# A change to a kernel

A Trainium2 kernel in raw Bass. Each change is traced through the code before it is run; then its result is given, and at the end why.

## The inputs

The reference program's inputs, by name, type and shape:

~~~text
L0_attn_x: float32 [2, 1024, 512]
L0_attn_wq: float32 [512, 4096]
L0_attn_wk: float32 [512, 1024]
L0_attn_wv: float32 [512, 1024]
L0_attn_wo: float32 [4096, 512]
L0_ffn_w12: float32 [1024, 512]
L0_ffn_b12: float32 [1024]
L0_ffn_w3: float32 [512, 512]
L0_ffn_b3: float32 [512]
L0_c: float32 [2, 512]
L0_wmod: float32 [512, 3072]
~~~

## The kernel

This version passes the check below. Parts that the changes do not touch are left out, as marked.

~~~python
from contextlib import ExitStack
import concourse.bass as bass
from concourse import mybir
P = 128
F32 = mybir.dt.float32
F32R = mybir.dt.float32r
U8 = mybir.dt.uint8
ALU = mybir.AluOpType
ACT = mybir.ActivationFunctionType
AX = mybir.AxisListType
EPS = 1e-5
MIN_GATE = 0.25
LOWEST = -3.4028234663852886e38
class Frame:
# ... lines 15 to 19 left out
    def wait(self, sem, per, k):
        if self.regs is None:
            if per * self.s + k > 0:
                self.eng.wait_ge(sem, per * self.s + k)
# ... lines 24 to 28 left out
        self.eng.wait_ge(sem, reg)
# ... lines 30 to 35 left out
def adaln_block(nc, x, wq, wk, wv, wo, w12, b12, w3, b3, cond, wmod, cos, sin, x1_spill, out):
    B, SEQ, D = x.shape
    DH = cos.shape[0]
    NKV = wk.shape[1] // DH
    G = wq.shape[1] // DH // NKV
    M = w3.shape[0]
    KT = D // P
    NT = SEQ // P
# ... lines 44 to 48 left out
    with ExitStack() as ctx:
        def sb(name, shape, dt):
            return ctx.enter_context(nc.sbuf_tensor(name, shape, dt))
        def sem(name):
            return ctx.enter_context(nc.semaphore(name))
# ... lines 54 to 60 left out
        wp = sb("wp", [P, 2, 6, 512], F32R)
# ... lines 62 to 66 left out
        bc = sbr("bc", [P, 3, B, D], F32)
        st = sb("st", [P, 5, 512], F32)
# ... lines 69 to 82 left out
        half = sb("half", [P, 1], F32)
        stat = sb("stat", [P, 2, 6], F32)
        hstat = sb("hstat", [P, 6], F32)
        hmv = sb("hmv", [P, 4], F32)
        mv = sb("mv", [P, 2, 4], F32)
        mx = sb("mx", [P, 2, G], F32)
        nb = sb("nb", [P, 2, G], F32)
        sums = sb("sums", [P, 2, G], F32)
        rs = sb("rs", [P, 2, G], F32)
        wm = [over(f"wm{i}", r, o, [P, KT, 512], F32) for i, (r, o) in enumerate(
            [("qT0", 0), ("qT0", 8192), ("y", 0), ("qT1", 0), ("qT1", 8192), ("y", 8192)])]
        grow = over("grow", "oT", 0, [B, 2, D], F32)
        crow = over("crow", "pT", 0, [B, 2, D], F32)
        gmag = over("gmag", "pm", 0, [B, D], F32)
        sel = over("sel", "xh", 0, [B, B, P], F32)
        c8 = over("c8", "pm", 7168, [B * KT, P], F32)
        hx = over("hx", "bc", 4096, [P, D], F32)
        hm = over("hm", "bc", 6144, [P, D], F32)
        hs = over("hs", "bc", 8192, [P, 2, KT, P], F32R)
        h_dram = [nc.dram_tensor(f"h_dram{i}", (P, 2, KT, SEQ), F32, kind="Internal").ap() for i in range(B)]
        g_dram = nc.dram_tensor("g_dram", (1, 2 * B * D), F32, kind="Internal").ap()
        x1a = over("x1a", "tab", 0, [P, CH, D], F32)
        x1b = over("x1b", "pm", 0, [P, CH, D], F32)
        pS = ctx.enter_context(nc.psum_tensor("pS", [P, 1024], F32))
        pTr, pAv, pOp, pXx, pP0, pP1 = (ctx.enter_context(nc.psum_tensor(n, [P, 512], F32))
                                        for n in ("pTr", "pAv", "pOp", "pXx", "pP0", "pP1"))
        pP = [pP0, pP1]
        s_const, s_tab, s_b3, s_c = sem("s_const"), sem("s_tab"), sem("s_b3"), sem("s_c")
        s_wm = [sem(f"s_wm{i}") for i in range(6)]
        s_cT, s_cact, s_cdve, s_row, s_rowc, s_mod, s_modT, s_gdve, s_gate, s_bc = (sem(n) for n in (
            "s_cT", "s_cact", "s_cdve", "s_row", "s_rowc", "s_mod", "s_modT", "s_gdve", "s_gate", "s_bc"))
        (u_scores, u_fill, u_merge, u_max, u_nbias, u_exp, u_rsum, u_norm, u_trans, u_phi, u_plo, u_mask, u_av,
         u_ohi, u_olo, u_op, u_y) = (sem(n) for n in (
             "u_scores", "u_fill", "u_merge", "u_max", "u_nbias", "u_exp", "u_rsum", "u_norm", "u_trans", "u_phi",
             "u_plo", "u_mask", "u_av", "u_ohi", "u_olo", "u_op", "u_y"))
        j_pe, j_act, j_done = sem("j_pe"), sem("j_act"), sem("j_done")
        v_turn, v_half = sem("v_turn"), sem("v_half")
        r_cos, r_sin, r_sum, r_hi = sem("r_cos"), sem("r_sin"), sem("r_sum"), sem("r_hi")
        w_in = [sem(f"w_in{i}") for i in range(5)]
        w_hi, w_lo = sem("w_hi"), sem("w_lo")
        x_in = [sem(f"x_in{i}") for i in range(2)]
        l_stat, l_var, l_rstd, l_norm, l_hi = (sem(n) for n in ("l_stat", "l_var", "l_rstd", "l_norm", "l_hi"))
        h_in, h_stat, h_var, h_rstd, h_norm, h_tr, h_act, h_hi, h_lo, h_store = (sem(n) for n in (
            "h_in", "h_stat", "h_var", "h_rstd", "h_norm", "h_tr", "h_act", "h_hi", "h_lo", "h_store"))
        h_ld = [sem(f"h_ld{i}") for i in range(2)]
        g_in = sem("g_in")
# ... lines 129 to 136 stand in the diff
        gate_banks = [pAv[:], pOp[:], pXx[:], pAv[:]]
        def window(a, hp):
            return 512 * a + 256 * hp
        def halves(first, step, width):
            return bass.AP(pS, first, [[1024, P], [512 + step, 2], [256, 2], [1, width]])
        def blocks(q, part):
            return q[:, part].rearrange("p h q -> p (h q)").rearrange("p (t h q) -> p t h q", t=2 * CH, h=G)
        block = ctx.enter_context(nc.Block())
        SLOT = {"K": 0, "Q0": 1, "Q1": 2, "Q2": 3, "Q3": 4, "V": 5}
        JOBS_OF_U = [("K", "Q0"), ("Q1",), ("Q2", "Q3"), ("V",)]
        PER_J, PER_U, PER_W, PER_R, PER_V = 12, NT, 10, 10, 2
        JB = 14
        def batch_of(s0):
            return s0 // NKV
        LN0, LN_TILES = 14, 8
        FFN_JOB = JB + PER_J * STEPS - 6
        xseq = [("ln", t) for t in range(NT)] + [("fin", t) for t in range(B * NT)]
        xpos = {e: i for i, e in enumerate(xseq)}
        def x_arrived(eng, e):
            i = xpos[e]
            eng.wait_ge(x_in[i % 2], 16 * (i // 2 + 1))
        def ln_job(L):
            if L < 4:
                return L
            if L < 8:
                return 6 + L
            return FFN_JOB + 12 + L - NT
        def ln_src(L):
            if L < NT:
                return xin[:, xpos[("ln", L)] % 2, :]
            return x1_tile(L)
        def x1_tile(t):
            if t < 4:
                return x1a[:, t, :]
            if t < 8:
                return x1b[:, t - 4, :]
            return y[:, t - 8, :]
        def ln_dst(L, part):
            if L < NT:
                return hT[:, part, :, L * P:(L + 1) * P]
            return qT[(L // 4) % 2][:, part, :, (L % 4) * P:(L % 4 + 1) * P]
        def weight_pieces(u):
            if u == 2:
                return [(6 + h, (wos[:, 0, h], wos[:, 1, h])) for h in range(G)]
            slots = {3: (0, 1, 2), 4: (3, 4), 5: (5,)}[u]
            return [(10 + i, (wp[:, 0, i, :], wp[:, 1, i, :])) for i in slots]
        @block.tensor
        def _(pe):
            def mm3(o, hi_l, lo_l, hi_r, lo_r, start, stop):
                nc.tensor.matmul(o, hi_l, hi_r, start=start, stop=False, skip_group_check=True)
                nc.tensor.matmul(o, hi_l, lo_r, start=False, stop=False, skip_group_check=True)
                return nc.tensor.matmul(o, lo_l, hi_r, start=False, stop=stop, skip_group_check=True)
            def trans(f, u):
# ... lines 190 to 192 left out
                for i in range(G):
                    last = nc.tensor.transpose(
                        pTr[:].rearrange("p (h a q) -> p a h q", h=G, a=2)[:, i // 2, 2 * (i % 2):2 * (i % 2) + 2, :],
                        pr[:, u % 2, i, :], ident[:].rearrange("p (h q) -> p h q", h=2))
                last.then_inc(u_trans, 1)
            def scores(f, u, b):
# ... lines 199 to 202 left out
                for a in range(2):
                    lo = 0 if t else P - 64 * a
                    ks = slice(t * P - P + 64 * a + lo, t * P + 64 * a + 64)
                    for hp in range(2):
# ... lines 207 to 209 left out
                        last = mm3(pS[:, at + lo:at + 192], q_hi, q_lo, kv[:, 0, 0, ks], kv[:, 1, 0, ks], True, True)
                last.then_inc(u_scores, 1)
            def p_times_v(f, u, b):
# ... lines 213 to 215 left out
                for own in ((1, 0) if t else (0,)):
                    tt = t - own
                    v_hi, v_lo = (kv[:, i, 1, tt * P:(tt + 1) * P] for i in range(2))
                    last = mm3(pAv[:], v_hi, v_lo, pm[:, own, 0].rearrange("p h q -> p (h q)"),
                               pm[:, own, 1].rearrange("p h q -> p (h q)"), own == 1 or t == 0, own == 0)
                last.then_inc(u_av, 1)
            def out_proj(f, u):
# ... lines 223 to 225 left out
                for h in range(G):
                    last = mm3(pOp[:], oT[:, 0, h], oT[:, 1, h], wos[:, 0, h], wos[:, 1, h], h == 0, h == G - 1)
                last.then_inc(u_op, 1)
# ... lines 229 to 234 left out
            def project(f, name, ch, j, w, r=None):
# ... lines 236 to 239 left out
                for k in range(KT):
                    last = mm3(o[:], wp[:, 0, i, k * P:(k + 1) * P], wp[:, 1, i, k * P:(k + 1) * P],
                               hT[:, 0, k, ch * CT:(ch + 1) * CT], hT[:, 1, k, ch * CT:(ch + 1) * CT],
                               k == 0, k == KT - 1)
                last.then_inc(j_pe, 1)
            def turn_v(f, j):
                f.wait(j_act, PER_J, j + 1)
                f.wait(j_done, PER_J, j - 5)
                for t in range(CH):
                    last = nc.tensor.transpose(pXx[:, t * P:(t + 1) * P], rB[:, j % 3, t * P:(t + 1) * P], ident[:])
                last.then_inc(v_turn, 1)
            def ln_transpose(L):
# ... lines 252 to 255 left out
                for k in range(KT):
                    last = nc.tensor.transpose(pP[j % 2][:, k * P:(k + 1) * P], xh[:, L % 2, k * P:(k + 1) * P],
                                               ident[:])
                last.then_inc(j_pe, 1)
            def weight_transpose(i):
                j = FFN_JOB + i
                W = 10 * STEPS + i
                bank_free(Frame(pe, 0), 0, j)
                pe.wait_ge(w_in[W % 5], 16 * (W // 5 + 1))
                for k in range(KT):
                    last = nc.tensor.transpose(pP[j % 2][:, k * P:(k + 1) * P], st[:, W % 5, k * P:(k + 1) * P],
                                               ident[:])
                last.then_inc(j_pe, 1)
            def side_transpose(f):
                f.wait(h_norm, 1, 1)
                f.wait(j_done, PER_J, JB + 6)
                for k in range(KT):
                    last = nc.tensor.transpose(pXx[:, k * P:(k + 1) * P], hx[:, k * P:(k + 1) * P], ident[:])
                last.then_inc(h_tr, 1)
# ... lines 275 to 302 left out
            def mod_row(r):
# ... lines 304 to 307 left out
                for k in range(KT):
                    last = nc.tensor.matmul(row_banks[r], csil[:, k, :], wm[w][:, k, :],
                                            start=(k == 0), stop=(k == KT - 1))
                last.then_inc(s_row, 1)
            def mod_columns(kind, copied):
                for i in range(2):
                    pe.wait_ge(s_rowc, copied + i)
                    for k in range(KT):
                        at = 8 * (kind + i) + 2 * k
                        last = nc.tensor.transpose(pXx[:, at:at + B], crow[:, i, k * P:(k + 1) * P], ident[0:B, 0:B])
                last.then_inc(s_mod, 1)
            pe.wait_ge(s_const, 5)
            pe.wait_ge(s_c, 16)
            nc.tensor.transpose(pXx[:, 0:B * KT], c8[:], ident[0:B * KT, 0:B * KT]).then_inc(s_cT, 1)
# ... lines 322 to 375 left out
                        unit_step(f, u, b, lambda: slot_jobs(f, u, b), lambda: slot_late(f, u, b))
                f = Frame(pe, s0 + NKV - 1)
                for u in range(2, NT):
                    def jobs():
                        if b == 0 or u < CH:
                            if u == CH:
                                pe.wait_ge(h_ld[0], 16)
                            slot_jobs(f, u, b)
                        else:
                            for i in (0, 1):
                                weight_pair(u, i)
                    def late():
                        if b == 0 or u < CH:
                            slot_late(f, u, b)
                        else:
                            for i in (2, 3):
                                weight_pair(u, i)
                            if u == 5:
                                side_transpose(f)
                    unit_step(f, u, b, jobs, late)
            def ff_up(i, between=lambda: None):
                c, mp = i // 4, i % 4
                if mp == 0 and c < 2:
                    pe.wait_ge(h_ld[c], 32 + 16 * c)
                elif mp == 0:
                    pe.wait_ge(j_done, ln_job(4 * c + 3) + 1)
                if i >= 2:
                    pe.wait_ge(f_silu, i - 1)
                    pe.wait_ge(f_x4, i - 1)
                banks = [pS[:, 0:512], pS[:, 512:1024]] if i % 2 == 0 else [pTr[:], pAv[:]]
                q = qT[c % 2]
                for part in range(2):
                    m = mp + 4 * part
                    for k in range(KT):
                        last = mm3(banks[part], hT[:, 0, k, m * P:(m + 1) * P], hT[:, 1, k, m * P:(m + 1) * P],
                                   q[:, 0, k, :], q[:, 1, k, :], k == 0, k == KT - 1)
                    if part == 0:
                        between()
                last.then_inc(f_pe, 1)
            def x4_of(c):
                return wos if c % 2 == 0 else kv[:].rearrange("p i a (m t) -> p i (a m) t", m=2)
            def ff_down(i):
                c, t = i // 4, i % 4
                pe.wait_ge(f_lo, 4 * c + 4)
                if i >= 2:
# ... lines 421 to 432 stand in the diff
            trans(fl, -1)
            pe.wait_ge(u_exp, PER_U * STEPS)
            ff_up(0)
            out_proj(fl, -2)
            p_times_v(fl, -1, 1)
            def last_unit():
                out_proj(fl, -1)
                pe.wait_ge(u_olo, PER_U * STEPS)
            pe.wait_ge(u_plo, PER_U * STEPS)
            ff_up(1, last_unit)
            ff_up(2)
            ff_up(3)
            for i in range(4, 16):
                if i < 12:
                    ln_transpose(4 + i)
                ff_up(i)
                ff_down(i - 4)
            for i in range(12, 16):
                ff_down(i)
        @block.scalar
        def _(act):
            def split_weight(f, dst, W, slot):
                f.wait(w_in[slot], 32, 16 * (W // 5 + 1))
                nc.scalar.copy(dst, st[:, slot, :]).then_inc(w_hi, 1)
            def result_hi(f, u):
                f.wait(u_av, PER_U, u + 1)
                nc.scalar.copy(oT[:, 0].rearrange("p h q -> p (h q)"), pAv[:]).then_inc(u_ohi, 1)
            def p_hi(f, u):
                f.wait(u_trans, PER_U, u + 1)
                f.wait(u_mask, PER_U, u)
                nc.scalar.copy(pT[:, 0].rearrange("p h q -> p (h q)"), pTr[:]).then_inc(u_phi, 1)
            def exps(f, u):
                f.wait(u_nbias, PER_U, u + 1)
                f.wait(u_trans, PER_U, u - 1)
                for i in range(G):
                    at = window(i // 2, i % 2) + 64 * (i // 2)
                    last = nc.scalar.activation(pr[:, u % 2, i, :], pS[:, at:at + P], ACT.Exp,
                                                bias=nb[:, u % 2, i:i + 1], scale=SCALE,
                                                accum_out=sums[:, u % 2, i:i + 1])
                last.then_inc(u_exp, 1)
            def swap(f, j):
                f.wait(j_pe, PER_J, j + 1)
                f.wait(j_done, PER_J, j - 2)
                r = j % 3
                nc.scalar.copy(rB[0:64, r, :], pP[j % 2][64:128, :])
# ... lines 478 to 490 left out
            def v_hi(f, ch, v):
                f.wait(v_turn, PER_V, v)
                nc.scalar.copy(kv[:, 0, 1, ch * CT:(ch + 1) * CT], pXx[:]).then_inc(v_half, 1)
# ... lines 494 to 511 left out
            def ln_act(L):
# ... lines 513 to 517 left out
                for k in range(KT):
                    last = nc.scalar.activation(rA[:, j % 3, k * P:(k + 1) * P], pP[j % 2][:, k * P:(k + 1) * P],
                                                ACT.Identity, bias=modT[:, kind, k, b:b + 1],
                                                scale=modT[:, kind + 1, k, b:b + 1])
                last.then_inc(j_act, 1)
# ... lines 523 to 526 left out
            def weight_tr_act(i):
                j = FFN_JOB + i
                act.wait_ge(j_pe, j + 1)
                dst = hT[:, 0, :, i * P:(i + 1) * P] if i < 8 else wp[:, 0, 0:4, (i - 8) * P:(i - 7) * P]
                last = nc.scalar.copy(dst, pP[j % 2][:].rearrange("p (k t) -> p k t", k=KT))
                last.then_inc(j_act, 1)
            def side_act(f, b):
# ... lines 534 to 536 left out
                for k in range(KT):
                    last = nc.scalar.activation(hm[:, k * P:(k + 1) * P], pXx[:, k * P:(k + 1) * P], ACT.Identity,
                                                bias=modT[:, kind, k, of:of + 1], scale=modT[:, kind + 1, k, of:of + 1])
                last.then_inc(h_act, 1)
# ... lines 541 to 564 left out
            nc.scalar.activation(cT[:, 0].rearrange("p b k -> p (b k)"), pXx[:, 0:B * KT], ACT.Exp, scale=-1.0
# ... lines 566 to 569 left out
            def gate_copies(pair):
                for i in (2 * pair, 2 * pair + 1):
                    act.wait_ge(s_gate, i + 1)
                    nc.scalar.copy(bc[:, i // 2, i % 2, :], gate_banks[i]).then_inc(s_bc, 1)
# ... lines 574 to 576 left out
            split_weight(f0, wp[:, 0, 0, :], 0, 0)
# ... lines 578 to 580 left out
            for k in range(1, 6):
                split_weight(f0, wp[:, 0, k, :], k, k % 5)
# ... lines 583 to 599 left out
            for b in range(B):
# ... lines 601 to 605 left out
                    jobs_act(f, u, b)
                for u in range(2):
                    unit_step(f, u, b, lambda: first_jobs(u), prev=s0 > 0 or u > 0, prev2=s0 > 0)
                if b == 0:
                    act.wait_ge(s_bc, 6)
                    act.dma_start(g_dram, bc[0:1, 1:3].rearrange("a g b d -> a (g b d)")).then_inc(h_store, 16)
                else:
                    act.wait_ge(s_modT, 2)
                with nc.scalar.Fori(s0, s0 + NKV - 1) as s:
                    f = Frame(act, s, regs, s0)
                    for u in range(2, NT + 2):
                        unit_step(f, u, b, lambda: jobs_act(f, u, b, js=u // NT))
                        if u == 6:
                            side_act(f, b)
                f = Frame(act, s0 + NKV - 1)
                for u in range(2, NT):
                    def jobs():
                        if b == 0 or u < CH:
                            jobs_act(f, u, b)
                        elif u < NT - 1:
                            weight_tr_act(4 * (u - CH)), weight_tr_act(4 * (u - CH) + 1)
                    unit_step(f, u, b, jobs, split=b == 0)
                    if u == 6:
                        side_act(f, b)
                    if b == 1 and CH <= u < NT - 1:
                        weight_tr_act(4 * (u - CH) + 2), weight_tr_act(4 * (u - CH) + 3)
            fl = Frame(act, STEPS)
            result_hi(fl, -2)
            p_hi(fl, -1)
            result_hi(fl, -1)
            def ff_act(i):
                c, mp = i // 4, i % 4
                act.wait_ge(f_pe, i + 1)
                if i >= 2:
                    act.wait_ge(f_x4, i - 1)
                bank = pS[:, 0:512] if i % 2 == 0 else pTr[:]
                nc.scalar.activation(pr[:, i % 2].rearrange("p h q -> p (h q)"), bank, ACT.Silu,
                                     bias=b12T[:, mp:mp + 1]).then_inc(f_silu, 1)
                act.wait_ge(f_x4, i + 1)
                if c >= 2 and mp == 0:
                    act.wait_ge(f_out, 4 * (c - 1))
                if c == 0 and mp == 0:
                    act.wait_ge(u_op, PER_U * STEPS)
                x4 = wos if c % 2 == 0 else kv[:].rearrange("p i a (m t) -> p i (a m) t", m=2)
                nc.scalar.copy(x4[:, 0, mp, :], rB[:, i % 3, :]).then_inc(f_hi, 1)
            for i in range(16):
# ... lines 652 to 657 stand in the diff
                f.wait(u_ohi, PER_U, u + 1)
                nc.vector.tensor_tensor(oT[:, 1].rearrange("p h q -> p (h q)"), pAv[:],
                                        oT[:, 0].rearrange("p h q -> p (h q)"), ALU.subtract).then_inc(u_olo, 1)
            def p_lo(f, u):
                f.wait(u_phi, PER_U, u + 1)
                nc.vector.tensor_tensor(pT[:, 1].rearrange("p h q -> p (h q)"), pTr[:],
                                        pT[:, 0].rearrange("p h q -> p (h q)"), ALU.subtract).then_inc(u_plo, 1)
            def merge(f, u):
                f.wait(u_scores, PER_U, u + 1)
                f.stand()
                if u % NT == 0:
                    nc.vector.memset(pS[:, 0:512].rearrange("p (h k) -> p h k", h=2)[:, :, 0:P], LOWEST)
                    nc.vector.memset(pS[:, 512:1024].rearrange("p (h k) -> p h k", h=2)[:, :, 0:64], LOWEST
                                     ).then_inc(u_fill, 1)
                    f.wait(u_fill, 1, u // NT + 1)
                    f.stand()
                nc.vector.copy_predicated(halves(0, P, 64), swapped[:].unsqueeze(2).to_broadcast([P, 2, 2, 64]),
                                          halves(P, -P, 64)).then_inc(u_merge, 1)
                f.wait(u_merge, PER_U, u + 1)
                nc.vector.tensor_reduce(mx[:, u % 2, :].rearrange("p (a h) -> p a h", a=2), halves(0, 64, P),
                                        AX.X, ALU.max, negate=True).then_inc(u_max, 1)
                f.wait(u_max, PER_U, u + 1)
                nc.vector.tensor_scalar(nb[:, u % 2, :], mx[:, u % 2, :], SCALE, None, ALU.mult
                                        ).then_inc(u_nbias, 1)
            def recip(f, u):
                f.wait(u_exp, PER_U, u + 1)
                nc.vector.reciprocal(rs[:, u % 2, :], sums[:, u % 2, :]).then_inc(u_rsum, 1)
            def rope_cos(f, ch, j):
                f.wait(j_act, PER_J, j + 1)
                f.wait(j_done, PER_J, j - 2)
                nc.vector.tensor_tensor(rA[:, j % 3, :], pP[j % 2][:], tab[:, 0, ch * CT:(ch + 1) * CT],
                                        ALU.mult).then_inc(r_cos, 1)
            def rope_sum(f, j, r):
                f.wait(r_sin, PER_R, r)
                f.wait(r_cos, PER_R, r)
                nc.vector.tensor_tensor(rA[:, j % 3, :], rA[:, j % 3, :], rB[:, j % 3, :], ALU.add
                                        ).then_inc(r_sum, 1)
            def rope_lo(f, name, ch, j, r):
                f.wait(r_hi, PER_R, r)
                if name == "K":
                    src = rA[:, j % 3, :]
                    dst, hi = (kv[:, i, 0, ch * CT:(ch + 1) * CT] for i in (1, 0))
                else:
                    src = rA[:, j % 3, :].rearrange("p (t q) -> p t q", q=64)
                    dst, hi = (blocks(qT[ch], i)[:, :, SLOT[name] - 1, :] for i in (1, 0))
                nc.vector.tensor_tensor(dst, src, hi, ALU.subtract).then_inc(j_done, 1)
            def v_lo(f, ch, v):
                f.wait(v_half, PER_V, v)
                nc.vector.tensor_tensor(kv[:, 1, 1, ch * CT:(ch + 1) * CT], pXx[:],
                                        kv[:, 0, 1, ch * CT:(ch + 1) * CT], ALU.subtract).then_inc(j_done, 1)
            def add_y(f, u, b):
# ... lines 709 to 711 left out
                nc.vector.tensor_tensor(y[:, t, :], y[:, t, :], pOp[:], ALU.add).then_inc(u_y, 1)
# ... lines 713 to 736 left out
            def ln_stats(L):
# ... lines 738 to 745 left out
                nc.vector.tensor_scalar(mv[:, L % 2, 2:3], mv[:, L % 2, 1:2], EPS, None, ALU.add
                                        ).then_inc(l_var, 1)
            def ln_apply(L):
# ... lines 749 to 751 left out
                nc.vector.tensor_scalar(xh[:, L % 2, :], ln_src(L), mv[:, L % 2, 0:1], mv[:, L % 2, 3:4],
                                        ALU.subtract, ALU.mult).then_inc(l_norm, 1)
# ... lines 754 to 765 left out
            def weight_tr_lo(i):
                j = FFN_JOB + i
                dve.wait_ge(j_act, j + 1)
                dst, hi = ((hT[:, a, :, i * P:(i + 1) * P] if i < 8 else wp[:, a, 0:4, (i - 8) * P:(i - 7) * P])
# ... lines 770 to 772 left out
            def side_stats(f):
# ... lines 774 to 780 left out
                nc.vector.tensor_scalar(hmv[:, 2:3], hmv[:, 1:2], EPS, None, ALU.add).then_inc(h_var, 1)
            def side_apply(f):
                f.wait(h_rstd, 1, 1)
                nc.vector.tensor_scalar(hx[:], hx[:], hmv[:, 0:1], hmv[:, 3:4], ALU.subtract, ALU.mult
# ... lines 785 to 789 left out
            def split_weight(f, dst, W, slot):
                f.wait(w_hi, PER_W, W + 1)
                nc.vector.tensor_tensor(dst[1], st[:, slot, :], dst[0], ALU.subtract).then_inc(w_lo, 1)
# ... lines 793 to 817 left out
            nc.vector.tensor_scalar(cT[:, 0], cT[:, 0], 1.0, None, ALU.add).then_inc(s_cdve, 1)
# ... lines 819 to 821 left out
            nc.vector.tensor_tensor(csil[:].rearrange("p k b -> p b k"),
                                    pXx[:, 0:B * KT].rearrange("p (b k) -> p b k", b=B), cT[:, 1], ALU.mult
# ... lines 824 to 831 left out
            def mod_out(kind):
                nc.vector.tensor_copy(modT[:, kind], pXx[:, 8 * kind:8 * kind + 8].rearrange(
                    "p (k b) -> p k b", k=KT))
                return nc.vector.tensor_scalar(modT[:, kind + 1], pXx[:, 8 * kind + 8:8 * kind + 16].rearrange(
                    "p (k b) -> p k b", k=KT), 1.0, None, ALU.add)
            dve.wait_ge(s_mod, 1)
            mod_out(0).then_inc(s_modT, 1)
            split_weight(f0, (wp[:, 0, 0, :], wp[:, 1, 0, :]), 0, 0)
            for L in range(4):
                ln_lo(L)
            for k in range(1, 6):
                split_weight(f0, (wp[:, 0, k, :], wp[:, 1, k, :]), k, k % 5)
            def gate_row(gate):
# ... lines 845 to 848 left out
                nc.vector.scalar_tensor_tensor(out=gmag[:], in0=g, scalar=4.0, in1=bank, op0=ALU.mult,
                                               op1=ALU.mult).then_inc(s_gdve, 1)
                dve.wait_ge(s_gdve, 3 * gate + 2)
                nc.vector.scalar_tensor_tensor(out=g, in0=gmag[:], scalar=2 * MIN_GATE, in1=g, op0=ALU.max,
                                               op1=ALU.mult).then_inc(s_gdve, 1)
# ... lines 854 to 870 left out
            for b in range(B):
# ... lines 872 to 880 left out
                if b == 0:
                    dve.wait_ge(s_bc, 4)
                    dve.wait_ge(s_b3, 48)
                    for i in range(B):
                        nc.vector.tensor_tensor(bc[:, 2, i, :], bc[:, 2, i, :], bc[:, 1, i, :], ALU.mult
# ... lines 886 to 898 left out
                            if u < NT - 1:
                                weight_tr_lo(4 * (u - CH)), weight_tr_lo(4 * (u - CH) + 1)
                    def late():
                        if b == 0 or u < CH:
                            late_dve(f, u)
                        elif u < NT - 1:
                            weight_tr_lo(4 * (u - CH) + 2), weight_tr_lo(4 * (u - CH) + 3)
                    unit_step(f, u, b, jobs, late, split=b == 0)
            fl = Frame(dve, STEPS)
            result_lo(fl, -2)
            p_lo(fl, -1)
            add_y(fl, -2, 1)
            result_lo(fl, -1)
            add_y(fl, -1, 1)
            def ff_x4(i):
                mp = i % 4
                dve.wait_ge(f_silu, i + 1)
                if i >= 3:
                    dve.wait_ge(f_hi, i - 2)
                    dve.wait_ge(f_lo, i - 2)
                bank = pS[:, 512:1024] if i % 2 == 0 else pAv[:]
                nc.vector.scalar_tensor_tensor(out=rB[:, i % 3, :], in0=bank, scalar=b12T[:, 4 + mp:5 + mp],
                                               in1=pr[:, i % 2].rearrange("p h q -> p (h q)"), op0=ALU.add,
                                               op1=ALU.mult).then_inc(f_x4, 1)
            def ff_lo(i):
                c, mp = i // 4, i % 4
                dve.wait_ge(f_hi, i + 1)
                x4 = wos if c % 2 == 0 else kv[:].rearrange("p i a (m t) -> p i (a m) t", m=2)
                nc.vector.tensor_tensor(x4[:, 1, mp, :], rB[:, i % 3, :], x4[:, 0, mp, :], ALU.subtract
                                        ).then_inc(f_lo, 1)
            def ff_gate(i):
                dve.wait_ge(f_out, i + 1)
                if i >= 5:
                    dve.wait_ge(s_store[i % 5], 16 * (i // 5))
                if i == 0:
                    dve.wait_ge(g_in, 16)
                nc.vector.tensor_tensor(st[:, i % 5, :], [pOp, pXx][i % 2][:], bc[:, 1, i // 8, :], ALU.mult
                                        ).then_inc(f_gated, 1)
            for i in range(16):
                if 3 <= i < 11:
                    ln_stats(5 + i)
                    ln_apply(5 + i)
                if 4 <= i < 12:
                    ln_lo(4 + i)
                ff_x4(i)
# ... lines 944 to 951 stand in the diff
                f.wait(u_plo, PER_U, u + 1)
                f.wait(u_av, PER_U, u)
                f.stand()
                for own in ((0, 1) if u % NT else (0,)):
                    for part in range(2):
                        sign, op = (1, ALU.is_ge) if own == 0 else (-1, ALU.is_gt)
                        last = nc.gpsimd.affine_select(out=pm[:, own, part], in_=pT[:, part], compare_op=op,
                                                       fill=0.0, base=0, pattern=[[0, G], [sign, P]],
                                                       channel_multiplier=-sign)
                last.then_inc(u_mask, 1)
            def normalise(f, u):
                f.wait(u_rsum, PER_U, u + 1)
                nc.gpsimd.tensor_tensor(pr[:, u % 2], pr[:, u % 2],
                                        rs[:, u % 2, :].unsqueeze(2).to_broadcast([P, G, P]), ALU.mult
                                        ).then_inc(u_norm, 1)
            def rope_sin(f, ch, j):
                f.wait(j_act, PER_J, j + 1)
                nc.gpsimd.tensor_tensor(rB[:, j % 3, :], rB[:, j % 3, :], tab[:, 1, ch * CT:(ch + 1) * CT],
                                        ALU.mult).then_inc(r_sin, 1)
            def jobs_pool(f, u, b, js=0):
                t = u % NT
                jb = JB + (0 if t < CH else 6) + PER_J * js
                for name in JOBS_OF_U[t % CH]:
                    if name != "V":
                        rope_sin(f, 1 if t < CH else 0, jb + SLOT[name])
            def ln_rstd(L):
                pool.wait_ge(l_var, L + 1)
                nc.gpsimd.tensor_tensor(mv[:, L % 2, 3:4], mv[:, L % 2, 2:3], half[:], ALU.pow).then_inc(l_rstd, 1)
            def side_rstd(f):
                f.wait(h_var, 1, 1)
                nc.gpsimd.tensor_tensor(hmv[:, 3:4], hmv[:, 2:3], half[:], ALU.pow).then_inc(h_rstd, 1)
            def unit_step(f, u, b, jobs, prev=True):
                if prev:
                    mask(f, u - 1)
                normalise(f, u)
                jobs()
                if u == 4:
                    side_rstd(f)
            def finish(f, u, b):
                t = u % NT
                f.wait(u_y, PER_U, u + 2)
                pool.wait_ge(s_bc, 2)
                nc.gpsimd.tensor_tensor(y[:, t, :], y[:, t, :], bc[:, 0, b, :], ALU.mult).then_inc(s_gated, 1)
                x_arrived(pool, ("fin", NT * b + t))
                pool.wait_ge(s_gated, NT * b + t + 1)
                nc.gpsimd.tensor_tensor(y[:, t, :], y[:, t, :], xin[:, xpos[("fin", NT * b + t)] % 2, :],
                                        ALU.add).then_inc(s_fin, 1)
# ... lines 999 to 1004 left out
            def residual_bias(i):
# ... lines 1006 to 1010 left out
                nc.gpsimd.tensor_tensor(x1_tile(i), x1_tile(i), bc[:, 2, i // NT, :], ALU.add).then_inc(f_resb, 1)
# ... lines 1012 to 1030 left out
            ln_rstd(6)
            ln_rstd(7)
            pool.wait_ge(s_row, 4)
            pool.memset(y[:, 0:NT // 2], 0.0).then_inc(u_y, 1)
            pool.memset(y[:, NT // 2:NT], 0.0).then_inc(s_zero, NKV - 1)
            regs = loop_registers(pool, "pool", (PER_J, PER_U, 1))
            for b in range(B):
                s0 = b * NKV
                f = Frame(pool, s0)
                for u in range(2):
                    unit_step(f, u, b, lambda: jobs_pool(f, u, b), prev=s0 > 0 or u > 0)
                    if b == 1:
                        finish(f, u - 2, 0)
                        spill(u + 5)
                        clear_y(u + 4)
                if b == 1:
                    spill(7)
                    clear_y(6)
                    clear_y(7)
                with nc.gpsimd.Fori(s0, s0 + NKV - 1) as s:
                    f = Frame(pool, s, regs, s0)
                    for u in range(2, NT + 2):
                        unit_step(f, u, b, lambda: jobs_pool(f, u, b, js=u // NT))
                f = Frame(pool, s0 + NKV - 1)
                for u in range(2, NT):
                    def jobs():
                        if b == 0 or u < CH:
                            jobs_pool(f, u, b)
                    unit_step(f, u, b, jobs)
                    finish(f, u - 2, b)
                    if b == 0 and u >= 3:
                        spill(u - 3)
                    if b == 0 and u >= 4:
                        clear_y(u - 4)
            fl = Frame(pool, STEPS)
            mask(fl, -1)
            finish(fl, -2, 1)
            finish(fl, -1, 1)
            def ff_residual(i):
                pool.wait_ge(f_gated, i + 1)
                pool.wait_ge(f_resb, i + 1)
                nc.gpsimd.tensor_tensor(st[:, i % 5, :], st[:, i % 5, :], x1_tile(i), ALU.add).then_inc(f_res, 1)
            for i in range(16):
                if 3 <= i < 11:
                    ln_rstd(5 + i)
# ... lines 1076 to 1082 stand in the diff
            def load_piece(f, W, src):
                slot = W % 5
                f.wait(w_lo, PER_W, W - 4)
                f.stand()
                sp.dma_start(st[:, slot, :] if src.shape[-1] == 512 and len(src.shape) == 2 else
                             st[:, slot, :].rearrange("p (k n) -> p k n", k=KT), src).then_inc(w_in[slot], 16)
            def column_piece(w, col):
                return w.rearrange("(k p) n -> p k n", p=P)[:, :, bass.ds(col, DH)]
            def load_wo(f, g):
                for h in range(G):
                    load_piece(f, 6 + h, wo[bass.ds(g * (G * DH) + h * DH, DH), :])
            def load_proj(f, g, W):
                load_piece(f, W, column_piece(wk, g * DH))
                for h in range(G):
                    load_piece(f, W + 1 + h, column_piece(wq, g * (G * DH) + h * DH))
                load_piece(f, W + 5, column_piece(wv, g * DH))
            def load_x(i):
                kind, t = xseq[i]
                if i >= 2:
                    before, tb = xseq[i - 2]
                    sp.wait_ge(l_norm if before == "ln" else s_fin, tb + 1)
                sp.dma_start(xin[:, i % 2, :], x[t // NT, (t % NT) * P:(t % NT + 1) * P, :]
                             ).then_inc(x_in[i % 2], 16)
            for i in range(4):
                load_x(i)
            f0 = Frame(sp, 0)
            load_piece(f0, 0, column_piece(wk, 0))
            def load_wmod(i):
                sp.dma_start(wm[i][:], wmod[:, i * D:(i + 1) * D].rearrange("(k p) n -> p k n", p=P)
                             ).then_inc(s_wm[i], 16)
            for h in range(G):
                load_piece(f0, 1 + h, column_piece(wq, h * DH))
                if h == 1:
                    load_wmod(ROW_BLOCK[2])
            sp.dma_start(tab[:, 0, :], cos).then_inc(s_tab, 16)
            sp.dma_start(tab[:, 1, :], sin).then_inc(s_tab, 16)
            load_x(4), load_x(5)
            load_piece(f0, 5, column_piece(wv, 0))
            for i in ROW_BLOCK[3:]:
                load_wmod(i)
            for b in range(B):
                sp.dma_start(bc[:, 2, b, :], b3.rearrange("(a n) -> a n", a=1).broadcast_to([P, D])
                             ).then_inc(s_b3, 16)
            sp.dma_start(b12T[:], b12.rearrange("(m p) -> p m", p=P),
                         allow_slow_non_contiguous=True).then_inc(s_b3, 16)
            for i in range(6, 8):
                load_x(i)
            def load_side(f, b, t):
# ... lines 1131 to 1136 left out
                sp.dma_start(hx[:], src).then_inc(h_in, 16)
            def store_side(f, b, t):
                f.wait(h_lo, 1, 1)
                f.stand()
                sp.dma_start(h_dram[b][:, :, :, bass.ds(t * P, P)], hs[:].bitcast(F32)).then_inc(h_store, 16)
            def load_h(dst, b, ch, tiles):
                at = slice(tiles[0] * P, (tiles[-1] + 1) * P)
                sp.wait_ge(h_store, 16 * (b * NKV + tiles[-1] + 2))
                sp.dma_start(dst.bitcast(F32), h_dram[b][:, :, :, at]).then_inc(h_ld[ch], 16)
            regs = loop_registers(sp, "sp", (PER_W, 16, 1))
            for b in range(B):
                s0 = b * NKV
                with nc.sync.Fori(s0, s0 + NKV - 1) as s:
                    f = Frame(sp, s, regs, s0)
# ... lines 1151 to 1154 left out
                f = Frame(sp, s0 + NKV - 1)
                load_wo(f, NKV - 1)
                load_side(f, b, NKV - 1)
                if b == 1:
                    load_x(16), load_x(17)
                if b == 0:
                    sp.wait_ge(j_pe, JB + PER_J * (NKV - 1))
                    load_h(hT[:, :, :, 0:CT], 0, 0, (0, 1, 2, 3))
                    load_x(8), load_x(9)
                    load_piece(f, 10, column_piece(wk, 0))
                    for h in range(G):
                        load_piece(f, 11 + h, column_piece(wq, h * DH))
                    load_x(10), load_x(11)
                    load_piece(f, 15, column_piece(wv, 0))
                    sp.wait_ge(j_pe, JB + PER_J * (NKV - 1) + 6)
                    load_h(hT[:, :, :, CT:CT + 3 * P], 0, 1, (4, 5, 6))
                    load_x(12), load_x(13)
                    store_side(f, 0, NKV - 1)
                    load_h(hT[:, :, :, CT + 3 * P:SEQ], 0, 1, (7,))
                    load_x(14), load_x(15)
            for i in range(12):
                W = 10 * STEPS + i
                if W - 5 >= 10 * STEPS:
                    sp.wait_ge(j_pe, FFN_JOB + i - 5 + 1)
                else:
                    sp.wait_ge(w_lo, W - 4)
                sp.dma_start(st[:, W % 5, :], w12[i * P:(i + 1) * P, :] if i < 8 else
                             w3[(i - 8) * P:(i - 7) * P, :]).then_inc(w_in[W % 5], 16)
                for tile in {3: (10, 11), 7: (12,), 11: (13,)}.get(i, ()):
                    load_x(xpos[("fin", tile)])
                if i == 8:
                    sp.wait_ge(j_done, JB + PER_J * (STEPS - 1) + 5)
                    for t in range(4):
                        sp.wait_ge(s_spill[t], 16)
                    sp.dma_start(x1a[:], x1_spill[0:CT, :].rearrange("(t p) d -> p t d", p=P)
                                 ).then_inc(x1_in[0], 16)
            sp.wait_ge(u_scores, PER_U * STEPS - CH)
            load_h(qT[0][:], 1, 0, (0, 1, 2, 3))
            store_side(Frame(sp, STEPS - 1), 1, NKV - 1)
            sp.wait_ge(u_scores, PER_U * STEPS)
            load_h(qT[1][:], 1, 1, (4, 5, 6, 7))
            sp.dma_start(bc[:, 1:3].rearrange("p g b d -> p (g b d)"), g_dram.broadcast_to([P, 2 * B * D])
                         ).then_inc(g_in, 16)
            for tile in (14, 15):
                load_x(xpos[("fin", tile)])
            for t in range(4, 8):
# ... lines 1201 to 1212 stand in the diff
    import numpy as _np
    import concourse.bacc as _bacc
    from concourse import mybir as _mybir
    from concourse.bass_utils import run_bass_kernel_spmd as _run
    nc = _bacc.Bacc("TRN2", target_bir_lowering=False, num_devices=1)
    arrays, args = {}, []
    def take(name, a):
        arrays[name] = a
        args.append(nc.dram_tensor(name, a.shape, _mybir.dt.from_np(a.dtype), kind="ExternalInput").ap())
    for name in _INS:
        take(f"in_{name}_dram", _np.ascontiguousarray(inputs[name]))
    seq, dh = inputs["L0_attn_x"].shape[1], 128
    half = dh // 2
    freq = (10000.0 ** (-_np.arange(half) / half)).astype(_np.float32)
    angle = (freq[:, None] * _np.arange(seq, dtype=_np.float32)[None, :]).astype(_np.float64)
    take("rope_cos", _np.concatenate([_np.cos(angle), _np.cos(angle)]).astype(_np.float32))
    take("rope_sin", _np.concatenate([-_np.sin(angle), _np.sin(angle)]).astype(_np.float32))
    spill = nc.dram_tensor("x1_spill", (seq, 512), _mybir.dt.float32, kind="Internal").ap()
    out = nc.dram_tensor("out_0_dram", (2, 1024, 512), _mybir.dt.float32, kind="ExternalOutput").ap()
    adaln_block(nc, *args, spill, out)
    r = _run(nc, [arrays], core_ids=[0])
    return r.results[0]["out_0_dram"]
~~~

## The check

Each version is built for the chip and then run in the instruction-level simulator with its race detector on. The run must end, and the outputs must be finite and agree with the reference within bounds. A version can fail by a data race, a semaphore race, a deadlock, NaN or inf, wrong values, a read of memory that it has not written, or a refusal by the build. The simulator fills memory that was never written with NaN and refuses most reads of bytes that still belong to an earlier tile. The race detector takes semaphore waits and drains, with what follows from them, as order. Queue order serves between TensorE's matmuls and transposes, except in the row-tile case below; on another engine it does not order a compute instruction's write after an earlier compute instruction's read, whatever the distance. It also counts as data races, when nothing orders them, two engines on one PSUM bank and 32-partition quadrant, reads included; two matmuls from different row tiles of one tiling mode into one bank and quadrant; and two Pool instructions in which different Q7 cores both read or both write the same 16 partitions, the cores being counted from each operand's start partition. A wait on an engine's compute instruction covers its earlier compute instructions. Most reads of SBUF or PSUM bytes last written under another tensor's name are refused, padding included.

## Change 1, to the kernel above

~~~diff
--- before.py
+++ after.py
@@ -129,8 +129,8 @@
         s_gated, s_fin, s_zero = sem("s_gated"), sem("s_fin"), sem("s_zero")
         s_spill = [sem(f"s_spill{i}") for i in range(NT)]
         x1_in = [sem(f"x1_in{i}") for i in range(2)]
-        f_pe, f_silu, f_x4, f_hi, f_lo, f_out, f_gated, f_res, f_resb = (sem(n) for n in (
-            "f_pe", "f_silu", "f_x4", "f_hi", "f_lo", "f_out", "f_gated", "f_res", "f_resb"))
+        f_pe, f_silu, f_x4, f_hi, f_lo, f_out, f_gated, f_res, f_resb, f_last = (sem(n) for n in (
+            "f_pe", "f_silu", "f_x4", "f_hi", "f_lo", "f_out", "f_gated", "f_res", "f_resb", "f_last"))
         s_store = [sem(f"s_store{i}") for i in range(5)]
         ROW_BLOCK = [0, 1, 2, 5, 3, 4]
         row_banks = [bank[0:B, :] for bank in (pTr, pAv, pOp, pAv, pTr, pOp)]
@@ -421,12 +421,13 @@
                     pe.wait_ge(f_gated, i - 1)
                 elif i == 0:
                     pe.wait_ge(u_y, PER_U * STEPS + 1)
-                o = [pOp, pXx][i % 2]
                 x4 = x4_of(c)
-                for m in range(4):
-                    last = mm3(o[:], x4[:, 0, m, t * P:(t + 1) * P], x4[:, 1, m, t * P:(t + 1) * P],
-                               wp[:, 0, m, :], wp[:, 1, m, :], m == 0, m == 3)
-                last.then_inc(f_out, 1)
+                for n in ((slice(0, 256), slice(256, 512)) if i == 15 else (slice(0, 512),)):
+                    o = pP0 if n.start else [pOp, pXx][i % 2]
+                    for m in range(4):
+                        last = mm3(o[:, n], x4[:, 0, m, t * P:(t + 1) * P], x4[:, 1, m, t * P:(t + 1) * P],
+                                   wp[:, 0, m, n], wp[:, 1, m, n], m == 0, m == 3)
+                    last.then_inc(f_out, 1)
             fl = Frame(pe, STEPS)
             pe.wait_ge(j_done, FFN_JOB + 12)
             p_times_v(fl, -2, 1)
@@ -652,6 +653,8 @@
                 if 4 <= i < 12:
                     ln_act(4 + i)
                 ff_act(i)
+            act.wait_ge(f_last, 2)
+            act.dma_start(out[1, 7 * P:8 * P, 256:512], st[:, 0, 256:512]).then_inc(s_store[0], 16)
         @block.vector
         def _(dve):
             def result_lo(f, u):
@@ -944,8 +947,16 @@
                 ff_lo(i)
                 if i >= 4:
                     ff_gate(i - 4)
-            for i in range(12, 16):
+            for i in range(12, 15):
                 ff_gate(i)
+            dve.wait_ge(s_store[0], 48)
+            for h in range(2):
+                n = slice(256 * h, 256 * h + 256)
+                dve.wait_ge(f_out, 16 + h)
+                nc.vector.tensor_tensor(st[:, 0, n], [pXx, pP0][h][:, n], bc[:, 1, 1, n], ALU.mult).then_inc(f_gated, 1)
+                dve.wait_ge(f_gated, 16 + h)
+                dve.wait_ge(f_resb, 16)
+                nc.vector.tensor_tensor(st[:, 0, n], st[:, 0, n], x1_tile(15)[:, n], ALU.add).then_inc(f_last, 1)
         @block.gpsimd
         def _(pool):
             def mask(f, u):
@@ -1076,7 +1087,7 @@
                 residual_bias(i)
                 if i >= 4:
                     ff_residual(i - 4)
-            for i in range(12, 16):
+            for i in range(12, 15):
                 ff_residual(i)
         @block.sync
         def _(sp):
@@ -1201,12 +1212,14 @@
                 sp.wait_ge(s_spill[t], 16)
             sp.wait_ge(u_av, PER_U * STEPS)
             sp.dma_start(x1b[:], x1_spill[CT:2 * CT, :].rearrange("(t p) d -> p t d", p=P)).then_inc(x1_in[1], 16)
-            for i in range(2 * NT):
+            for i in range(2 * NT - 1):
                 sp.wait_ge(f_res, i + 1)
                 sp.dma_start(out[i // NT, (i % NT) * P:(i % NT + 1) * P, :], st[:, i % 5, :]
                              ).then_inc(s_store[i % 5], 16)
+            sp.wait_ge(f_last, 1)
+            sp.dma_start(out[1, 7 * P:8 * P, 0:256], st[:, 0, 0:256]).then_inc(s_store[0], 16)
             for i in range(5):
-                sp.wait_ge(s_store[i], 16 * ((2 * NT - i + 4) // 5))
+                sp.wait_ge(s_store[i], 16 * (5 if i == 0 else 3))
 _INS = ["L0_attn_x", "L0_attn_wq", "L0_attn_wk", "L0_attn_wv", "L0_attn_wo", "L0_ffn_w12", "L0_ffn_b12", "L0_ffn_w3",
         "L0_ffn_b3", "L0_c", "L0_wmod"]
 def kernel(**inputs):
~~~

### Trace

Step 1. Hunks in order.
- Semaphores: one new name, `f_last`.
- PE `ff_down`: trip 15 splits into columns 0:256 in pXx and 256:512 in pP0, with one `f_out` increment each; other trips keep one 512-wide slice.
- ACT: after its 16 trips, waits `f_last` 2 and stores st slot 0, columns 256:512, on `s_store[0]`.
- DVE: `ff_gate` stops at 14; tile 15 is gated and added in halves in st slot 0, using `f_gated`, `f_resb`, `f_last`.
- Pool: `ff_residual` stops at 14.
- SP: the store loop ends at 14, half 0 of tile 15 is stored after `f_last` 1, and the final counts become 80 for slot 0 and 48 for the others.

Step 2. Slices on PE. For i = 0 the tuple holds only `slice(0, 512)`; `n.start` is 0 and false, so `o` is pOp. Trip 7 gives pXx, as before. Trip 15 has first start 0, so pXx, then start 256, so pP0. `wp[:, 0, m, n]` is [128,256] and `o[:, n]` is [128,256]. c = 3, t = 3, so x4 is the kv view, unchanged. Each half starts with m == 0, start=True, and ends with stop at m == 3. The start clears the bits of the whole bank, but each bank holds only one open group, so no sum is lost.

Step 3. Is pP0 free when PE writes it? Its late users are `ln_transpose` jobs with j = FFN_JOB + 12 + L - 8. FFN_JOB = 14 + 12*STEPS - 6 is even, so L = 14 lands on the even bank pP0 and L = 15 on pP1. ACT reads pP0 in `ln_act(14)`, at its trip 10. PE's trip 15 first meets `pe.wait_ge(f_lo, 4 * c + 4)`, 16. That increment is `ff_lo(15)`, which waited `f_hi` 16, issued by ACT in `ff_act(15)`, after `ln_act(14)`. Since a wait on an engine's compute instruction covers its earlier compute instructions, ACT's reads are closed. Any earlier DVE access, such as the low part of a transposed weight, precedes `ff_lo(15)` on DVE and is covered by the same wait.

Step 4. Is pXx free? Its last reader is `ff_gate(13)`, which brings `f_gated` to 14. PE at i = 15 waits `f_gated` i - 1 = 14. Closed.

Step 5. Bank sharing during the tail. After `f_out` 16, DVE reads pXx while PE may still write pP0. pS takes two banks and the six 512-column fp32 tensors one each, eight in all, so these are different banks. The Trainium skill's PSUM page makes only the same bank and quadrant a collision. DVE touches pP0 after `dve.wait_ge(f_out, 17)`, which the last matmul of the second half raises. No later PE work touches either bank.

Step 6. Counts on `f_out`. Trips 0 to 14 give 15, the halves 16 and 17. ACT's wait is `4 * (c - 1)`, at most 8, and `ff_gate` waits up to 15. All increments come from PE in program order, so no wait can be met by another trip's increment.

Step 7. Counts on `f_gated`. `ff_gate(0..14)` gives 15; half 0 makes 16, half 1 makes 17. DVE's own waits 16 and 17 order the in-place add after the multiply, which matters because the skill's VectorE page says the drain alone does not make a same-engine read-after-write safe. Pool waits at most 15 and PE 14. All are reachable.

Step 8. Slot st[:, 0]. Earlier tiles there are 0, 5 and 10. The removed `ff_gate(15)` would have waited `s_store[0]` 16*3 = 48; the new `dve.wait_ge(s_store[0], 48)` replaces it. Tile 10's store followed `f_res` 11, so Pool's access is covered too. Pool may be adding tile 14 in slot 4 meanwhile: other bytes. The other wait removed with `ff_gate`, `g_in`, belongs to i == 0 and was already passed by DVE.

Step 9. Could the 48 be met by a half store's increments? SP issues half 0 only after `f_last` 1 and ACT half 1 only after `f_last` 2; both values come from DVE after its wait for 48. So only the three old stores can meet it. Tile 5's store comes after gate 5, which waited 16, and tile 10's after gate 10, which waited 32, so those steps stay distinct.

Step 10. The removed `ff_residual(15)` waited `f_gated` 16 and `f_resb` 16. DVE now waits both before reading `x1_tile(15)`, which is y[:, 7, :]. `residual_bias(15)` still runs at Pool's trip 15 and follows only `ff_residual(10)`, needing `f_gated` 11. Does this form a cycle? After its trip 10, DVE reaches gates 11 to 14 without waiting for anything from Pool except stores of tiles up to 9 (gate 14 needs `s_store[4]` 32, tiles 4 and 9). `f_res` 10 is raised at Pool's trip 13. The 48 for slot 0 needs `f_res` 11, raised at trip 14. Nothing waits backwards. The inner waits of `residual_bias` are among the left-out lines; the hunk leaves them unchanged.

Step 11. Operands of the new DVE instructions. The multiply takes one PSUM input and bc in SBUF; the add takes two SBUF inputs, both starting at partition 0. All are fp32, [128,256]. bc[:, 1, 1] agrees with 15 // 8 = 1. Half 1's writes are columns 256:512, while SP's store reads 0:256, so they do not overlap.

Step 12. Stores. SP loops i = 0..14, three per slot; `f_res` reaches 15 and the last wait is 15. Slot 0 then receives two more, 5 * 16 = 80; the others stay at 48, equal to (19 - 1)//5 = 3 for i = 1 down to (20 - 4)//5 = 3 for i = 4. The final 80 requires every increment, so which DMA lands first does not matter. Two issuing engines on one semaphore also occurs with `h_store`. DMA from ACT is HWDGE and plain fp32. Output columns 0:256 and 256:512 of rows 896 to 1023 cover tile 15 once. ACT waits `f_last` 2 before reading bytes written by DVE's second add.

Step 13. Forecast. No fault is found. The riskiest new access is PE's write of pP0[:, 256:512], closed by `pe.wait_ge(f_lo, 4 * c + 4)` at 16 through `f_hi` 16. The next is the reuse of st slot 0, closed by the wait for 48. The version should pass.

Verdict before the run: it passes the check (chance of passing: 94 in 100).

### Result

The version passed the check. It also gave the right result on a Trainium2 chip.

## Why change 1 passed

A near version failed with a data race:

~~~text
PsumBankConflict: PSUM bank conflict (core 0): DVE READ(pXx) and the earlier PE WRITE(pXx) both use PSUM bank 5, partitions 0-31, and nothing orders them: the earlier instruction is PE instruction #7545 and engine DVE is only synchronized with PE instructions through #7533.
Prior Instruction I-3425 :  PE Matmult out=[dt.float32@pXx_set+256:[[512, 128], [1, 256]]] in=[dt.float32r@wp_set+1792:[[6144, 128], [1, 256]], dt.float32r@kv_set+3968:[[4096, 128], [1, 128]]] start_tensor_calc=False stop_tensor_calc=True tile_size=(128, 128) tile_position=(0, 0)  update:S[f_out]++1
[cut]
~~~

From that version to this one:

~~~diff
--- before.py
+++ after.py
@@ -422,7 +422,7 @@
                 elif i == 0:
                     pe.wait_ge(u_y, PER_U * STEPS + 1)
-                o = [pOp, pXx][i % 2]
                 x4 = x4_of(c)
                 for n in ((slice(0, 256), slice(256, 512)) if i == 15 else (slice(0, 512),)):
+                    o = pP0 if n.start else [pOp, pXx][i % 2]
                     for m in range(4):
                         last = mm3(o[:, n], x4[:, 0, m, t * P:(t + 1) * P], x4[:, 1, m, t * P:(t + 1) * P],
@@ -954,5 +954,5 @@
                 n = slice(256 * h, 256 * h + 256)
                 dve.wait_ge(f_out, 16 + h)
-                nc.vector.tensor_tensor(st[:, 0, n], pXx[:, n], bc[:, 1, 1, n], ALU.mult).then_inc(f_gated, 1)
+                nc.vector.tensor_tensor(st[:, 0, n], [pXx, pP0][h][:, n], bc[:, 1, 1, n], ALU.mult).then_inc(f_gated, 1)
                 dve.wait_ge(f_gated, 16 + h)
                 dve.wait_ge(f_resb, 16)
~~~

The risky overlap is the last tile's tail. Once `f_out` reaches 16, DVE multiplies the first half while PE may still run the second half's twelve matmuls. The line that keeps this safe is `o = pP0 if n.start else [pOp, pXx][i % 2]`. It puts columns 256:512 in another bank, and DVE reads `[pXx, pP0][h][:, n]`, touching pP0 only after `f_out` 17.

In the near version both halves went to pXx. Its message names DVE READ(pXx) against PE instruction #7545, which writes at offset 256 with 256 columns. DVE was ordered only through #7533. The gap is 12, which is 4 values of `m` times 3 matmuls. So the read is likely the first half's, after `f_out` 16, and the blamed write is the second half's last matmul. Disjoint columns did not help.

The rule is in the message and the PSUM page: two engines must not be unordered on one bank and 32-partition quadrant.

The borrowed bank is free. `ln_act(14)` is its last printed ACT reader and comes before `ff_act(15)`, whose `f_hi` 16 leads to `f_lo` 16, for which PE waits. The slot-0 rewrite is held by `dve.wait_ge(s_store[0], 48)`.

The trace in hindsight. The forecast was right. Step 5 decided it: different banks for the two halves, and `f_out` 17 before pP0 is read. Steps 3 and 4 closed the free-bank question.

Step 12 is false in one expression: it gives "(20 - 4)//5 = 3 for i = 4" beside "(19 - 1)//5". With 15 tiles in the loop the count is (19 - i)//5, so i = 4 gives 15//5 = 3; 20 - i belongs to the old 16 tiles. The final 48 and 80 stand.

Step 10 left the inner waits of `residual_bias` unseen. The pass settles in the simulator that they form no cycle, and also the sharing of `s_store[0]` by two issuing engines. The chip run gave the right result.

To carry over. When one matmul tile is split so that another engine drains the first part while TensorE fills the second, check that the parts lie in different PSUM banks or different 32-partition quadrants, not merely in different columns. Then check that the borrowed bank's last reader is ordered before the new write.
